# A change to a kernel

A Trainium2 kernel in Tile. Each change is traced through the code before it is run; then its result is given, and at the end why.

## The inputs

The reference program's inputs, by name, type and shape:

~~~text
x: float32 [16, 1024, 32, 32]
L0_conv_w_conv1: float32 [256, 1024]
L0_conv_bn1_s: float32 [256]
L0_conv_bn1_b: float32 [256]
L0_conv_wq: float32 [256, 256]
L0_conv_bnq_s: float32 [256]
L0_conv_bnq_b: float32 [256]
L0_conv_wk: float32 [256, 256]
L0_conv_bnk_s: float32 [256]
L0_conv_bnk_b: float32 [256]
L0_conv_wv: float32 [256, 256]
L0_conv_bnv_s: float32 [256]
L0_conv_bnv_b: float32 [256]
L0_conv_pos_h: float32 [256, 3, 1]
L0_conv_pos_w: float32 [256, 1, 3]
L0_conv_bnatt_s: float32 [256]
L0_conv_bnatt_b: float32 [256]
L0_conv_w_conv3: float32 [1024, 256]
L0_conv_bn3_s: float32 [1024]
L0_conv_bn3_b: float32 [1024]
L1_conv_w1: float32 [256, 1024, 1, 1]
L1_conv_w2: float32 [256, 256, 3, 3]
L1_conv_w3: float32 [1024, 256, 1, 1]
L1_conv_g1: float32 [256]
L1_conv_b1: float32 [256]
L1_conv_m1: float32 [256]
L1_conv_v1: float32 [256]
L1_conv_g2: float32 [256]
L1_conv_b2: float32 [256]
L1_conv_m2: float32 [256]
L1_conv_v2: float32 [256]
L1_conv_g3: float32 [1024]
L1_conv_b3: float32 [1024]
L1_conv_m3: float32 [1024]
L1_conv_v3: float32 [1024]
~~~

## The kernel

This version passes the check below. Parts that the changes do not touch are left out, as marked.

~~~python
from contextlib import ExitStack
import concourse.bass as bass
import concourse.tile as tile
from concourse import mybir
from concourse._compat import with_exitstack
from concourse.ap import AP
F32 = mybir.dt.float32
AF = mybir.ActivationFunctionType
ALU = mybir.AluOpType
AX = mybir.AxisListType
P = 128
B, C, H, W = 16, 1024, 32, 32
HW = H * W
WID = 256
NC = C // P
NW = WID // P
HALF = HW // 2
HROWS = H // 2
KK = 9
HEAD_DIM = 8
EPS = 1e-5
RELU = AF.Relu
CHUNKS = 8
NJ = 4
JROWS = H // NJ
JPIX = JROWS * W
PW = W + 2
HALO = (JROWS + 2) * PW
NPOS = 4
G = P // HEAD_DIM
NH = NW * G
NI = 6
NK = 4
TR = H // 4
TILES = TR * TR
_PARAMS = [
# ... lines 37 to 48 left out
_COL = {}
_NPAR = 0
# ... lines 51 to 53 left out
_NBN = NW + NW + NC
@with_exitstack
def sa_bottleneck_kernel(ctx: ExitStack, tc: tile.TileContext, x, w1t, wqkvt, w3t, u1t, u2t, u3t, params, out):
    nc = tc.nc
    ctx.enter_context(tc.manual_schedule())
    const = ctx.enter_context(tc.tile_pool(name="const", bufs=1))
    wpool = ctx.enter_context(tc.tile_pool(name="wpool", bufs=6))
    xpool = ctx.enter_context(tc.tile_pool(name="xpool", bufs=CHUNKS))
    hpool = ctx.enter_context(tc.tile_pool(name="hpool", bufs=5))
    apool = ctx.enter_context(tc.tile_pool(name="apool", bufs=1))
    ppool = ctx.enter_context(tc.tile_pool(name="ppool", bufs=4))
    zpool = ctx.enter_context(tc.tile_pool(name="zpool", bufs=3))
    psum = ctx.enter_context(tc.tile_pool(name="psum", bufs=4, space=bass.MemoryType.PSUM))
    dram = ctx.enter_context(tc.tile_pool(name="dram", bufs=1, space=bass.MemoryType.DRAM))
    par = const.tile([P, _NPAR], F32, tag="par", name="par")
    nc.scalar.dma_start(par, params)
    uw = dram.tile([NI, 3, P, NW, 2, WID], F32, tag="uw", name="uw")
    ws = dram.tile([2, 2, P, NW, C // 2], F32, tag="ws", name="ws")
    COLUMNS = (1, 3, 2, 4, 0, 5)
    ROWS = ((1, 2), (3, 4), (0, 5))
    queue, pieces, last_use = [], {}, {}
    def source(name, half):
        if name[0] == "U":
            return uw[int(name[1]), half]
        if name in ("w3", "u3"):
            return ws[name == "u3", half]
        if name[1] == "1":
            src = {"w1": w1t, "u1": u1t}[name].rearrange("(c p) n -> p c n", p=P)
            return src[:, half * NC // 2 : (half + 1) * NC // 2]
        at = {"wqk": slice(0, 2 * WID), "wv": slice(2 * WID, 3 * WID)}[name]
        return wqkvt.rearrange("(c p) n -> p c n", p=P)[:, :, at]
    def more_weights():
        if not queue:
            return
        key = name, of, half = queue.pop(0)
        t = wpool.tile([P, HW], F32, tag="w", name=f"{name}{half}_{of[0]}")
        src = source(name, half)
        n, k = src.shape[-1], 1
        for d in src.shape[1:-1]:
            k *= d
        view = t[:, : k * n].rearrange("p (c n) -> p c n", n=n)
        if len(src.shape) == 4:
            view = t.rearrange("p (m j o) -> p m j o", m=NW, j=2)
        if of[1] == 0 and name == "w1":
            for c in range(k):
                nc.sync.dma_start(view[:, c], src[:, c])
        else:
            nc.sync.dma_start(view, src)
        pieces[key] = view
    def done_with(key):
        if last_use[key] == now[0]:
            more_weights()
    now = [0]
    def col(name, j, n=1):
        return par[:, _COL[name] + j : _COL[name] + j + n]
    def bn_block(name):
        return par[:, _COL[name] : _COL[name] + _NBN]
    bn_inv = const.tile([P, _NBN], F32, tag="bn_inv", name="bn_inv")
    bn_sh = const.tile([P, _NBN], F32, tag="bn_sh", name="bn_sh")
    bn_a = const.tile([P, _NBN], F32, tag="bn_a", name="bn_a")
    bn_r = const.tile([P, _NBN], F32, tag="bn_r", name="bn_r")
    bn_t = const.tile([P, _NBN], F32, tag="bn_t", name="bn_t")
# ... lines 116 to 125 left out
    members = const.tile([P, G], F32, tag="members", name="members")
# ... lines 127 to 137 left out
    offsets = const.tile([P, NW, NPOS], F32, tag="offsets", name="offsets")
    pos = const.tile([P, NW, G, NPOS], F32, tag="pos", name="pos")
    for n in range(NW):
        for half, name in enumerate(("L0_conv_pos_h", "L0_conv_pos_w")):
# ... lines 142 to 153 left out
    ones = const.tile([P, P], F32, tag="ones", name="ones")
    nc.gpsimd.memset(ones, 1.0)
    eye = const.tile([P, P], F32, tag="eye", name="eye")
# ... lines 157 to 159 left out
    kp = const.tile([P, NW, H + 2, PW], F32, tag="kp", name="kp")
    nc.gpsimd.memset(kp, 0.0)
    vh = const.tile([P, NW * (H + 2), PW], F32, tag="vh", name="vh")
    scaled = {}
    def load_scaled():
        rooms = vh.rearrange("p r w -> p (r w)"), hpool.tile([P, 2 * HW], F32, tag="h", name="scaled")
        for which, src in enumerate((w3t, u3t)):
            for half in range(2):
                at = rooms[which][:, half * HW :][:, :HW].rearrange("p (n o) -> p n o", n=NW)
                nc.scalar.dma_start(at, src.rearrange("(n p) o -> p n o", p=P)[:, :, halves(half)])
                scaled[which, half] = at
    def clear_hidden():
        nc.gpsimd.memset(vh, 0.0)
    def scale_weights(which):
        scale = (col("L0_conv_bn3_s", 0, NC), bn_inv[:, 2 * NW : 2 * NW + NC])[which]
        row = psum.tile([P, C], F32, tag="ps", name="row")
        diag = ppool.tile([P, 2 * HW], F32, tag="t", name="diag")[:, :C]
        nc.vector.tensor_tensor(
            diag.rearrange("p (o m) -> p o m", m=P),
            eye.unsqueeze(1).to_broadcast([P, NC, P]),
            scale.unsqueeze(2).to_broadcast([P, NC, P]),
            ALU.mult,
        )
        for half in range(2):
            nc.tensor.matmul(row[:, halves(half)], ones, diag[:, halves(half)], start=True, stop=True)
        for half in range(2):
            t = scaled[which, half]
            nc.vector.tensor_tensor(
                t, t, row[:, halves(half)].unsqueeze(1).to_broadcast([P, NW, HALF]), ALU.mult
            )
            nc.sync.dma_start(ws[which, half], t)
    taps = []
    def load_taps():
        n = 3 * WID
        for m, (tag, shape) in enumerate((("e", [P, KK, JPIX]), ("bnv", [P, HEAD_DIM, HALO]))):
            t = apool.tile(shape, F32, tag=tag, name="g").rearrange("p a b -> p (a b)")
            g = [t[:, i * n : (i + 1) * n] for i in range(3)]
            for i in range(3):
                nc.scalar.dma_start(g[i], u2t[m * P : (m + 1) * P, i * n : (i + 1) * n])
            taps.append(g)
    def winograd_weights():
        n = 3 * WID
        one, two, three = (ppool.tile([P, 2 * HW], F32, tag="t", name="g") for _ in range(3))
        def sums(dst, a, s, t0, t1):
            nc.scalar.activation(t0, a[1], AF.Identity, scale=-1 / 6)
            nc.scalar.activation(t1, a[1], AF.Identity, scale=1 / 12)
            nc.vector.tensor_add(s, a[0], a[2])
            for to, op in zip(dst[1:3], (ALU.add, ALU.subtract)):
                nc.vector.scalar_tensor_tensor(to, s, -1 / 6, t0, ALU.mult, op)
            nc.vector.scalar_tensor_tensor(s, a[0], 0.25, a[2], ALU.mult, ALU.add)
            for to, op in zip(dst[3:5], (ALU.add, ALU.subtract)):
                nc.vector.scalar_tensor_tensor(to, s, 1 / 6, t1, ALU.mult, op)
            nc.scalar.activation(dst[0], a[0], AF.Identity, scale=0.25)
            if dst[5] is not None:
                nc.scalar.activation(dst[5], a[2], AF.Identity)
        def along(m, i, row):
            t = hpool.tile([P, 2 * HW], F32, tag="h", name="u")[:, : NI * WID]
            u = t.rearrange("p (j o) -> p j o", j=NI)
            small = three[:, 2 * n :].rearrange("p (j o) -> p j o", o=WID)
            sums(
                [u[:, COLUMNS.index(j)] for j in range(NI)],
                [row[:, j * WID : (j + 1) * WID] for j in range(3)],
                small[:, 0], small[:, 1], one[:, 2 * n : 2 * n + WID],
            )
            nc.sync.dma_start(uw[i, :, :, m].rearrange("k p j o -> p k (j o)"), t.rearrange("p (k n) -> p k n", k=3))
        for m, g in enumerate(taps):
            rows_ = [one[:, :n], one[:, n : 2 * n], two[:, :n], two[:, n : 2 * n], three[:, :n]]
            s = three[:, n : 2 * n]
            t = hpool.tile([P, 2 * HW], F32, tag="h", name="t")
            sums(rows_ + [None], g, s, t[:, :n], t[:, n : 2 * n])
            yield 6.0
            for i, row in enumerate(rows_ + [g[2]]):
                along(m, i, row)
                yield 3.0
    def inside(t, n):
        return t[:, n, 1 : 1 + H, 1 : 1 + W]
    def rows(ap):
        return ap.rearrange("p (r w) -> p r w", w=W)
    def halves(half):
        return slice(half * HALF, (half + 1) * HALF)
    loads, loaded, stored, credits, freed = [], {}, {}, [CHUNKS], []
    def more_loads():
        while credits[0] and loads:
# ... lines 243 to 253 left out
            t = xpool.tile([P, HW], F32, tag="x", name=f"{kind}_{b}_{c}".translate(str.maketrans(" ,", "__", "()")))
            (nc.scalar if kind == "x" and b == 0 else nc.gpsimd).dma_start(t, src)
            loaded[loads.pop(0)] = t
            credits[0] -= 1
    def free(late):
        if late:
            freed.append(1)
            credits[0] += len(freed) - 1
            del freed[1:]
        else:
            credits[0] += 1 + len(freed)
            freed.clear()
        more_loads()
    def piece(name, half):
        return name, owner[now[0], name, half], half
    def reduce_part(c, ps, src, name):
        key = piece(name, c * 2 // NC)
        wt = pieces[key]
        for n in range(NW):
            for half in range(2):
                nc.tensor.matmul(
                    ps[n][:, halves(half)],
                    wt[:, c % (NC // 2), n * P : (n + 1) * P],
                    src[:, halves(half)],
                    start=(c == 0),
                    stop=(c == NC - 1),
                )
        if c % (NC // 2) == NC // 2 - 1:
            done_with(key)
    def two_sums():
        return [psum.tile([P, HW], F32, tag="ps", name="ps") for _ in range(NW)]
    class Expand:
        def __init__(self, name, b, kind, shift):
            self.name, self.b, self.kind, self.shift = name, b, kind, shift
            self.ahead, self.tiles = {}, {}
        def seed(self, o):
            ps = psum.tile([P, HW], F32, tag="ps", name="ps")
            t = self.tiles[o] = loaded.pop((self.kind, self.b, o))
            nc.scalar.activation(ps, t, AF.Identity)
            self.ahead[o] = ps
        def products(self, o):
            key = piece(self.name, o * 2 // NC)
            for half in range(2):
                for n in range(NW):
                    nc.tensor.matmul(
                        self.ahead[o][:, halves(half)],
                        pieces[key][:, n, o % (NC // 2) * P :][:, :P],
                        self.src[:, n, halves(half)],
                        start=False,
                        stop=(n == NW - 1),
                        skip_group_check=True,
                    )
            if o % (NC // 2) == NC // 2 - 1:
                done_with(key)
        def result(self, o, to):
            t = self.tiles.pop(o)
            nc.scalar.activation(t, self.ahead.pop(o), RELU, bias=self.shift(o), scale=1.0)
            nc.scalar.dma_start(to, t)
            return t
    sums = {}
    def expand(name, b):
        if (name, b) not in sums:
            sums[name, b] = (
                Expand(name, b, "s", lambda o: col("L0_conv_bn3_b", o))
                if name == "w3"
                else Expand(name, b, "r", lambda o: bn_sh[:, 2 * NW + o : 2 * NW + o + 1])
            )
        return sums[name, b]
    hidden, projected, attended = {}, {}, {}
    CHUNK, GROUP, RELAY = 3.43, 1.72, 13.0
    def by_quarter(name, b, width, per):
        t = dram.tile([NJ, NW, P * per // HEAD_DIM, width], F32, tag=f"{name}{b}", name=name)
        return t.rearrange("j n c w -> n c j w"), t.rearrange("j n (g d) w -> (j n g) (d w)", d=per)
    def project(b):
        h = hidden.pop(b)
        def conv(which, n):
            ps = psum.tile([P, HW], F32, tag="ps", name="ps")
            name, at = ("wqk", which * WID) if which < 2 else ("wv", 0)
            key, at = piece(name, 0), at + n * P
            for half in range(2):
                for m in range(NW):
                    nc.tensor.matmul(
                        ps[:, halves(half)],
                        pieces[key][:, m, at : at + P],
                        h[:, m, halves(half)],
                        start=(m == 0),
                        stop=(m == NW - 1),
                    )
            if n == NW - 1 and which:
                done_with(key)
            return ps
        def norm(dst, src, name, n, func):
            nc.scalar.activation(
                dst, src, func,
                bias=col(f"L0_conv_{name}_b", n), scale=col(f"L0_conv_{name}_s", n),
            )
        def halo(name, which, func):
            room, backs[name] = by_quarter(name, b, HALO, HEAD_DIM)
            for n in range(NW):
                norm(inside(kp, n), rows(conv(which, n)), name, n, func)
                block = kp[:, n]
                nc.sync.dma_start(
                    room[n], AP(block.tensor, block.offset, [block.ap[0], [JROWS * PW, NJ], [1, HALO]])
                )
                yield CHUNK
        backs = relaid[b] = {}
        q = ppool.tile([P, NW, HW], F32, tag="t", name=f"q_{b}")
        room, backs["q"] = by_quarter("q", b, JPIX, HEAD_DIM)
        for n in range(NW):
            norm(q[:, n, :], conv(0, n), "bnq", n, RELU)
            nc.sync.dma_start(room[n], q[:, n, :].rearrange("p (j w) -> p j w", j=NJ))
            yield CHUNK
        def positions():
            ps = psum.tile([P, HW], F32, tag="ps", name="ps")
            for half in range(2):
                for n in range(NW):
                    nc.tensor.matmul(
                        ps[n * G * NPOS : (n + 1) * G * NPOS, halves(half)],
                        pos[:, n].rearrange("p g t -> p (g t)"),
                        q[:, n, halves(half)],
                        start=True,
                        stop=True,
                    )
            by_offset = q[:, 0, :]
# ... lines 378 to 382 left out
        for n, cost in enumerate(halo("bnk", 1, RELU)):
# ... lines 384 to 392 left out
        for n, cost in enumerate(halo("bnv", 2, AF.Identity)):
# ... lines 394 to 397 left out
    relaid, written, room_for, come = {}, set(), {("qk", 0), ("v", 0)}, {}
    def relay(what, b):
        if not ((what, b) in written and (what, b) in room_for):
            return
        come[what, b] = max(side.vector, side.tensor) if b else side.tensor
        moved, backs = projected.setdefault(b, {}), relaid[b]
        if what == "qk":
            shapes = (("q", "qc", [HEAD_DIM, JPIX]), ("bnk", "bnk", [HEAD_DIM, HALO]), ("pos", "pc", [NPOS, JPIX]))
        else:
            shapes = (("bnv", "bnv", [HEAD_DIM, HALO]),)
        for name, tag, shape in shapes:
            t = apool.tile([P] + shape, F32, tag=tag, name=f"{tag}_{b}")
            nc.gpsimd.dma_start(t.rearrange("p d w -> p (d w)"), backs[name])
            moved[name] = t.rearrange("p d (r w) -> p d r w", w=PW) if shape[1] == HALO else t
    def make_room(what, b):
        room_for.add((what, b))
        relay(what, b)
    def by_row(t):
        return t.rearrange("p d (r w) -> p d r w", w=W)
    def logits(b):
        qc, kc = (projected[b][name] for name in ("q", "bnk"))
        e = apool.tile([P, KK, JPIX], F32, tag="e", name=f"e_{b}")
        for k in range(KK):
            i, j = divmod(k, 3)
            t = ppool.tile([P, HEAD_DIM, JPIX], F32, tag="t", name="prod")
            nc.vector.tensor_tensor(
                by_row(t), by_row(qc), kc[:, :, i : i + JROWS, j : j + W], ALU.mult
            )
            yield 2.3
            nc.vector.tensor_add(t[:, 0:4], t[:, 0:4], t[:, 4:8])
            nc.vector.tensor_add(t[:, 0:2], t[:, 0:2], t[:, 2:4])
            nc.vector.tensor_add(e[:, k, :], t[:, 0], t[:, 1])
            yield 2.4
        pc = projected[b]["pos"]
        by_tap = e.rearrange("p (i j) n -> p i j n", i=3)
        shape = [P, 2, 3, JPIX]
        part = by_tap[:, 0:2]
        nc.vector.tensor_tensor(part, part, pc[:, 0:2].unsqueeze(2).to_broadcast(shape), ALU.add)
        shape = [P, 3, 2, JPIX]
        part = by_tap[:, :, 0:2]
        nc.vector.tensor_tensor(part, part, pc[:, 2:4].unsqueeze(1).to_broadcast(shape), ALU.add)
        yield 3.5
        def tree(op, dst):
            t = ppool.tile([P, 2 * HW], F32, tag="t", name="tree")[:, :HW]
            t = t.rearrange("p (k n) -> p k n", k=4)
            nc.vector.tensor_tensor(t, e[:, 0:4, :], e[:, 4:8, :], op)
            nc.vector.tensor_tensor(t[:, 0:2, :], t[:, 0:2, :], t[:, 2:4, :], op)
            nc.vector.tensor_tensor(dst, t[:, 0, :], t[:, 1, :], op)
            nc.vector.tensor_tensor(dst, dst, e[:, 8, :], op)
        mx = apool.tile([P, JPIX], F32, tag="mx", name="mx")
        tree(ALU.max, mx)
        yield 2.7
        nc.vector.tensor_tensor(e, e, mx.unsqueeze(1).to_broadcast([P, KK, JPIX]), ALU.subtract)
        yield 2.6
        yield None
        nc.scalar.activation(e, e, AF.Exp)
        yield 3.0
        make_room("qk", b + 1)
        se = apool.tile([P, JPIX], F32, tag="mx", name="se")
        tree(ALU.add, se)
        nc.vector.reciprocal(se, se)
        yield 3.9
        weights_of[b] = e, se
    weights_of = {}
    def weighted(b):
        e, se = weights_of.pop(b)
        vc = projected.pop(b)["bnv"]
        acc = ppool.tile([P, HEAD_DIM, JPIX], F32, tag="t", name="acc")
        def term(k, dst):
            i, j = divmod(k, 3)
            nc.vector.tensor_tensor(
                by_row(dst),
                rows(e[:, k, :]).unsqueeze(1).to_broadcast([P, HEAD_DIM, JROWS, W]),
                vc[:, :, i : i + JROWS, j : j + W],
                ALU.mult,
            )
        term(0, acc)
        yield 2.3
        for k in range(1, KK):
            t = ppool.tile([P, HEAD_DIM, JPIX], F32, tag="t", name="term")
            term(k, t)
            nc.vector.tensor_add(acc, acc, t)
            yield 4.6
        nc.vector.tensor_mul(acc, acc, se.unsqueeze(1).to_broadcast([P, HEAD_DIM, JPIX]))
        summed[b], back = by_quarter("a", b, JPIX, HEAD_DIM)
        nc.sync.dma_start(back, acc.rearrange("p d w -> p (d w)"))
        make_room("v", b + 1)
        side.ready[b] = side.vector + 2.3 + RELAY
        fetch_attended()
        yield 2.3
    summed, next_fused = {}, [0]
    def fetch_attended():
        b = next_fused[0]
        if b in summed and b not in attended and b not in relu_done:
            a = attended[b] = hpool.tile([P, NW, HW], F32, tag="h", name=f"a_{b}")
            for n in range(NW):
                nc.sync.dma_start(a[:, n, :].rearrange("p (j w) -> p j w", j=NJ), summed[b][n])
            side.ready[b] = max(side.ready[b], side.tensor + 8.0)
    def finish_attended(b):
        if b in relu_done:
            return
        relu_done.add(b)
        for n in range(NW):
            nc.scalar.activation(
                attended[b][:, n, :], attended[b][:, n, :], RELU,
                bias=col("L0_conv_bnatt_b", n), scale=col("L0_conv_bnatt_s", n),
            )
    relu_done = set()
    def attend(b):
        yield from logits(b)
        yield "v"
        yield from weighted(b)
    forms, form_rooms = {}, {}
    def form_room(b):
        b -= b % NK
        if b not in form_rooms:
            t = dram.tile([NI, 3, P, NK, TILES * NW * 2], F32, tag=f"v{b}", name="v")
            form_rooms[b] = {(i, two): t[i, two] for i in range(NI) for two in range(3)}
        return form_rooms[b]
    def transform(b):
        lines = NW * (H + 2)
        def scaled_sum(to, a, by, b):
            nc.vector.scalar_tensor_tensor(to, a, by, b, ALU.mult, ALU.add)
        def first_two(to, d):
            scaled_sum(to[0], d[2], -4.0, d[4])
            scaled_sum(to[1], d[1], -4.0, d[3])
            nc.vector.tensor_tensor(to[0], to[0], to[1], ALU.add)
            scaled_sum(to[1], to[1], -2.0, to[0])
        def next_two(to, d):
            nc.vector.tensor_tensor(to[0], d[4], d[2], ALU.subtract)
            nc.vector.tensor_tensor(to[1], d[3], d[1], ALU.subtract)
            scaled_sum(to[0], to[1], 2.0, to[0])
            scaled_sum(to[1], to[1], -4.0, to[0])
        def outer_two(to, d):
            for i in range(2):
                scaled_sum(to[i], d[i + 2], -5.0, d[i + 4])
                scaled_sum(to[i], d[i], 4.0, to[i])
        pairs = ((first_two, (1, 2)), (next_two, (3, 4)), (outer_two, (0, 5)))
        t = [ppool.tile([P, 3, TR, lines], F32, tag="t", name="form") for _ in range(2)]
        cols = [AP(vh.tensor, vh.offset + j, [vh.ap[0], [PW, lines], [4, TR]]) for j in range(NI)]
        for make, two in pairs:
            at = [COLUMNS.index(j) for j in two]
            make([t[a // 3][:, a % 3].rearrange("p c l -> p l c") for a in at], cols)
            yield 2.9
        room = form_room(b)
        lines = [u.rearrange("p j c (m r) -> p (j c m) r", m=NW) for u in t]
        for make, two in pairs:
            v = [zpool.tile([P, HW], F32, tag="z", name="v")[:, : 3 * TILES * NW * 2] for _ in two]
            for half in range(2):
                n = 3 * TILES * NW
                make(
                    [u[:, half * n :][:, :n].rearrange("p (l r) -> p l r", r=TR) for u in v],
                    [lines[half][:, :, i : i + 4 * TR - 3 : 4] for i in range(NI)],
                )
            for i, u in zip(two, v):
                u = u.rearrange("p (k n) -> p k n", k=3)
                whole = form_rooms[b - b % NK][i, 0]
                nc.sync.dma_start(
                    AP(
                        whole.tensor, whole[:, b % NK].offset,
                        [[NK * TILES * NW * 2, P], [P * NK * TILES * NW * 2, 3], [1, TILES * NW * 2]],
                    ),
                    u,
                )
            yield 4.5
        forms[b - b % NK] = forms.get(b - b % NK, 0) + 1
        more_loads()
    def winograd_conv(b):
        ys = [hpool.tile([P, NW, HW], F32, tag="h", name=f"y_{b + k}") for k in range(NK)]
        for k in range(NK):
            hidden_one[b + k] = ys[k]
        place = [
            [y.rearrange("p n (r four w) -> p four (n r) w", four=4, w=W)[:, r] for r in range(4)] for y in ys
        ]
        acc, ones, twos, z = {}, {}, {}, {}
        def products(i, two):
            if i not in acc:
                acc[i] = psum.tile([P, 2, NK, NW, TILES], F32, tag="ps", name="ps")
            key = piece(f"U{i}", two)
            v = loaded.pop(("V", b, (i, two))).rearrange("p (k j c m r) -> p j m k r c", k=NK, j=2, c=TR, m=NW)
            for at in range(2):
                start = two == 0 or (two == 2 and at == 1)
                for n in range(NW):
                    for m in range(NW):
                        nc.tensor.matmul(
                            acc[i][:, at, :, n, :],
                            pieces[key][:, m, at, n * P : (n + 1) * P],
                            v[:, at, m],
                            start=(start and m == 0 and n == 0),
                            stop=(m == NW - 1),
                            skip_group_check=True,
                        )
            done_with(key)
            free(False)
        def pair(t):
            return t.rearrange("p (a n) -> p a n", a=2)
        def bank(i, at):
            return acc[i][:, at].rearrange("p k n t -> p (k n t)")
        def copied(i, of, by):
            t = of[i] = zpool.tile([P, HW], F32, tag="z", name="z")
            nc.scalar.activation(t, acc[i].rearrange("p a k n t -> p (a k n t)"), AF.Identity, scale=by)
        def scaled_sum(to, a, by, b):
            nc.vector.scalar_tensor_tensor(to, a, by, b, ALU.mult, ALU.add)
        def along(i):
            nc.vector.tensor_tensor(ones[i], ones[i], twos[i], ALU.subtract)
            t = z[i] = ppool.tile([P, 2 * HW], F32, tag="t", name="z")
            to = t.rearrange("p (n c) -> p c n", c=4)
            d, s = pair(ones[i]), pair(twos[i])
            scaled_sum(to[:, 1], d[:, 1], 2.0, d[:, 0])
            scaled_sum(to[:, 3], d[:, 1], 8.0, d[:, 0])
            scaled_sum(to[:, 2], s[:, 1], 4.0, s[:, 0])
            return 3.4
        def last(i):
            to = z[i].rearrange("p (n c) -> p c n", c=4)
            nc.vector.tensor_tensor(to[:, 0], pair(twos[i])[:, 1], bank(i, 0), ALU.add)
            nc.vector.tensor_tensor(to[:, 3], to[:, 3], bank(i, 1), ALU.add)
            def of_image(i, k):
                return z[i][:, k * NW * HW // 4 :][:, : NW * HW // 4].rearrange("p (l w) -> p l w", w=W)
            if i in (1, 3):
                return 1.4
            if i == 2:
                for k in range(NK):
                    nc.vector.tensor_tensor(place[k][0], of_image(1, k), of_image(2, k), ALU.add)
                    nc.vector.tensor_tensor(place[k][1], of_image(1, k), of_image(2, k), ALU.subtract)
                return 7.0
# ... lines 623 to 634 left out
        for one, two in ROWS:
            for part in range(3):
                for i in (one, two):
# ... lines 638 to 640 left out
                    elif part == 1:
                        copied(i, twos, 1.0)
                        side.other(along(i))
                    else:
                        side.other(last(i))
                    yield CHUNK
    hidden_one = {}
    def finish_winograd(b):
        y = hidden_one[b]
        for n in range(NW):
            nc.scalar.activation(
                y[:, n, :], y[:, n, :], RELU,
                bias=bn_sh[:, NW + n : NW + n + 1], scale=bn_inv[:, NW + n : NW + n + 1],
            )
    class Side:
        def __init__(self):
            self.tensor = self.vector = 20.0
            self.jobs, self.ready = [], {}
        def add(self, b):
            self.jobs.append({"b": b, "parts": attend(b), "needs": "qk", "waits": False})
        def first(self, b, parts, at):
            place = sum("at" in job for job in self.jobs)
            self.jobs.insert(place, {"b": b, "parts": parts, "at": at})
        def begins(self):
            job = self.jobs[0]
            if "at" in job:
                return max(self.vector, job["at"])
            what = job["needs"], job["b"]
            return max(self.vector + 0.5 * job["waits"], come[what] + RELAY if what in come else 1e6)
        def step(self):
            job = self.jobs[0]
            waits = job.get("waits")
            self.vector = self.begins() - (0.5 if waits else 0.0)
            if waits:
                self.tensor = max(self.tensor, self.vector + 0.5)
                self.vector = self.tensor
                job["waits"] = False
            cost = next(job["parts"], "end")
            if cost == "end":
                self.jobs.remove(job)
            elif cost == "v":
                job["needs"] = cost
            elif cost is None:
                job["waits"] = job["b"] > 0
            else:
                self.vector += cost
        def run(self):
            while self.jobs and self.begins() < self.tensor:
                self.step()
        def passes(self, us, leave=True):
            self.tensor += us
            if leave:
                self.run()
        def other(self, us):
            self.vector = max(self.vector, self.tensor) + us
        def finish(self, b):
            while any(job["b"] == b for job in self.jobs):
                self.step()
        def until(self, us):
            self.tensor = max(self.tensor, us)
            self.run()
    side = Side()
    stages = []
    for text in (
# ... lines 705 to 708 left out
    ):
        for word in text.split():
            b, _, of = word[1:].partition(":")
            for letter in "CQV" if word[0] == "P" else word[0]:
                kind = {"C": "conv1", "Q": "qk", "V": "v", "F": "fused", "W": "wino", "U": "u3"}[letter]
                stages.append((kind, int(b), [int(o) for o in of] or range(NC)))
    def weights_of_stage(kind, b, of):
        if kind == "conv1":
            return [("w1", half) for half in range(2)]
# ... lines 718 to 729 left out
    for at, (kind, b, of) in enumerate(stages):
        for name, half in weights_of_stage(kind, b, of):
# ... lines 732 to 747 left out
    def first_conv(b):
        ps = two_sums()
        for c in range(NC):
            reduce_part(c, ps, loaded.pop(("x", b, c)), "w1")
            free(False)
            if c == NC - 1:
                h = hidden[b] = hpool.tile([P, NW, HW], F32, tag="h", name=f"h_{b}")
                for n in range(NW):
                    nc.scalar.activation(
                        h[:, n, :], ps[n], RELU, bias=col("L0_conv_bn1_b", n), scale=col("L0_conv_bn1_s", n)
                    )
            yield CHUNK
    def hidden_rows(n):
        return vh[:, n * (H + 2) + 1 :][:, :H, 1 : 1 + W]
    def fused(b, then):
# ... lines 763 to 768 left out
        following = [(conv3, o) for o in range(2, NC)] + then
        done, ps = {}, None
        for o in range(NC + 1):
            if o < NC:
                conv3.products(o)
                room = stored[b, o] = dram.tile([P, HW], F32, tag=f"r{b}_{o}", name="r")
                done[o] = conv3.result(o, room)
                if o < len(following):
                    into, which = following[o]
                    into.seed(which)
                yield CHUNK
            if o:
                ps = ps or two_sums()
                reduce_part(o - 1, ps, done.pop(o - 1), "u1")
                free(True)
                if o == NC:
                    for n in range(NW):
                        nc.scalar.activation(
                            hidden_rows(n), rows(ps[n]), RELU,
                            bias=bn_sh[:, n : n + 1], scale=bn_inv[:, n : n + 1],
                        )
                    side.first(None, transform(b), side.tensor + CHUNK + 2.5)
                yield CHUNK
    def last_sum(b, of, then):
        last = expand("u3", b)
        last.src = hidden_one[b]
        following = [(last, o) for o in of[2:]] + then
        for at, o in enumerate(of):
            last.products(o)
            if at < len(following):
                into, which = following[at]
                into.seed(which)
            last.result(o, out[b, o * P : (o + 1) * P, :])
            free(True)
            yield CHUNK
    def seeds(at):
        if at < len(stages):
            kind, b, of = stages[at]
            if kind in ("fused", "u3"):
                return [(expand("w3" if kind == "fused" else "u3", b), o) for o in of[:2]]
        return []
    hooks = {}
    def run(at):
        now[0] = at
        kind, b, of = stages[at]
        then = seeds(at + 1)
        for after in stages[at : at + 3]:
            if after[0] == "fused":
                next_fused[0] = after[1]
                break
        fetch_attended()
        if kind == "fused":
            parts, count = fused(b, then), 2 * NC
        elif kind == "u3":
            parts, count = last_sum(b, of, then), len(of)
        elif kind == "conv1":
            parts, count = first_conv(b), NC
        elif kind == "qk":
            parts, count = projections.setdefault(b, project(b)), 5
        elif kind == "v":
            parts, count = projections[b], 2
        else:
            while any("at" in job for job in side.jobs):
                side.step()
            parts, count = winograd_conv(b), 18
        alone = kind not in ("fused", "u3")
        for part in range(count):
            if alone and then and part >= count - 2 and kind != "wino":
                into, which = then[part - count + 2]
                if which not in into.ahead and which not in into.tiles:
                    into.seed(which)
            if made:
                finish_winograd(made.pop(0))
            cost = next(parts)
            if part == 0 and kind == "fused" and stages[at + 1][0] == "fused":
                next_fused[0] = stages[at + 1][1]
            fetch_attended()
            side.passes(cost, leave=kind != "wino")
            if kind != "wino":
                for c in list(attended):
                    if side.ready[c] + 8 < side.tensor:
                        finish_attended(c)
            if (kind, b, part) in hooks:
                hooks[kind, b, part]()
        if kind == "wino":
            following = then or seeds(at + 2)
            following[0][0].seed(following[0][1])
            finish_winograd(b)
            made.extend(range(b + 1, b + NK))
            if then:
                following[1][0].seed(following[1][1])
                finish_winograd(made.pop(0))
    made = []
    def at_first():
        more_loads()
        load_taps()
        load_scaled()
        for _ in range(4):
            more_weights()
        side.first(None, winograd_weights(), 24.0)
        hooks["v", 0, 0] = lambda: scale_weights(0)
        hooks["v", 0, 1] = lambda: scale_weights(1)
        hooks["conv1", 2, 0] = clear_hidden
    at_first()
    for at in range(len(stages)):
        run(at)
def kernel(**inputs):
# ... lines 876 to 881 left out
    def columns(v):
        v = v.reshape(-1, P, v.size // v.shape[0])
        return v.transpose(1, 0, 2).reshape(P, -1)
# ... lines 885 to 896 left out
    for name, v in layout.items():
        v = _np.ascontiguousarray(v)
        arrays[f"in_{name}_dram"] = v
        args.append(
            nc.dram_tensor(f"in_{name}_dram", v.shape, _mybir.dt.from_np(v.dtype), kind="ExternalInput").ap()
        )
    args.append(nc.dram_tensor("out_0_dram", (B, C, HW), _mybir.dt.float32, kind="ExternalOutput").ap())
# ... lines 904 to 908 left out
~~~

## The check

Each version is built for the chip and then run in the instruction-level simulator with its race detector on. The run must end, and the outputs must be finite and agree with the reference within bounds. A version can fail by a data race, a semaphore race, a deadlock, NaN or inf, wrong values, a read of memory that it has not written, or a refusal by the build. The simulator fills memory that was never written with NaN and refuses most reads of bytes that still belong to an earlier tile. Tile gives a tile its slot at its first write; tiles of one tag take their slots in the order in which the code first writes them, while other ready work may be reordered; a deadlock over slots is found when the kernel is built.

## Change 1, to the kernel above

~~~diff
--- before.py
+++ after.py
@@ -61,7 +61,7 @@
     xpool = ctx.enter_context(tc.tile_pool(name="xpool", bufs=CHUNKS))
     hpool = ctx.enter_context(tc.tile_pool(name="hpool", bufs=5))
     apool = ctx.enter_context(tc.tile_pool(name="apool", bufs=1))
-    ppool = ctx.enter_context(tc.tile_pool(name="ppool", bufs=4))
+    ppool = ctx.enter_context(tc.tile_pool(name="ppool", bufs=2))
     zpool = ctx.enter_context(tc.tile_pool(name="zpool", bufs=3))
     psum = ctx.enter_context(tc.tile_pool(name="psum", bufs=4, space=bass.MemoryType.PSUM))
     dram = ctx.enter_context(tc.tile_pool(name="dram", bufs=1, space=bass.MemoryType.DRAM))
@@ -173,7 +173,7 @@
     def scale_weights(which):
         scale = (col("L0_conv_bn3_s", 0, NC), bn_inv[:, 2 * NW : 2 * NW + NC])[which]
         row = psum.tile([P, C], F32, tag="ps", name="row")
-        diag = ppool.tile([P, 2 * HW], F32, tag="t", name="diag")[:, :C]
+        diag = zpool.tile([P, HW], F32, tag="z", name="diag")
         nc.vector.tensor_tensor(
             diag.rearrange("p (o m) -> p o m", m=P),
             eye.unsqueeze(1).to_broadcast([P, NC, P]),
@@ -199,7 +199,8 @@
             taps.append(g)
     def winograd_weights():
         n = 3 * WID
-        one, two, three = (ppool.tile([P, 2 * HW], F32, tag="t", name="g") for _ in range(3))
+        first, second = (ppool.tile([P, 4 * HW], F32, tag="t", name="g") for _ in range(2))
+        one, two, three = first[:, : 2 * HW], first[:, 2 * HW :], second[:, : 2 * HW]
         def sums(dst, a, s, t0, t1):
             nc.scalar.activation(t0, a[1], AF.Identity, scale=-1 / 6)
             nc.scalar.activation(t1, a[1], AF.Identity, scale=1 / 12)
@@ -224,8 +225,7 @@
             nc.sync.dma_start(uw[i, :, :, m].rearrange("k p j o -> p k (j o)"), t.rearrange("p (k n) -> p k n", k=3))
         for m, g in enumerate(taps):
             rows_ = [one[:, :n], one[:, n : 2 * n], two[:, :n], two[:, n : 2 * n], three[:, :n]]
-            s = three[:, n : 2 * n]
-            t = hpool.tile([P, 2 * HW], F32, tag="h", name="t")
+            s, t = three[:, n : 2 * n], second[:, 2 * HW :]
             sums(rows_ + [None], g, s, t[:, :n], t[:, n : 2 * n])
             yield 6.0
             for i, row in enumerate(rows_ + [g[2]]):
@@ -320,7 +320,7 @@
             )
         return sums[name, b]
     hidden, projected, attended = {}, {}, {}
-    CHUNK, GROUP, RELAY = 3.43, 1.72, 13.0
+    CHUNK, RELAY, EXP, LATE = 3.43, 13.0, 3.0, 30.0
     def by_quarter(name, b, width, per):
         t = dram.tile([NJ, NW, P * per // HEAD_DIM, width], F32, tag=f"{name}{b}", name=name)
         return t.rearrange("j n c w -> n c j w"), t.rearrange("j n (g d) w -> (j n g) (d w)", d=per)
@@ -357,7 +357,7 @@
                 )
                 yield CHUNK
         backs = relaid[b] = {}
-        q = ppool.tile([P, NW, HW], F32, tag="t", name=f"q_{b}")
+        q = hpool.tile([P, NW, HW], F32, tag="h", name=f"q_{b}")
         room, backs["q"] = by_quarter("q", b, JPIX, HEAD_DIM)
         for n in range(NW):
             norm(q[:, n, :], conv(0, n), "bnq", n, RELU)
@@ -417,17 +417,20 @@
     def logits(b):
         qc, kc = (projected[b][name] for name in ("q", "bnk"))
         e = apool.tile([P, KK, JPIX], F32, tag="e", name=f"e_{b}")
-        for k in range(KK):
-            i, j = divmod(k, 3)
-            t = ppool.tile([P, HEAD_DIM, JPIX], F32, tag="t", name="prod")
-            nc.vector.tensor_tensor(
-                by_row(t), by_row(qc), kc[:, :, i : i + JROWS, j : j + W], ALU.mult
-            )
-            yield 2.3
-            nc.vector.tensor_add(t[:, 0:4], t[:, 0:4], t[:, 4:8])
-            nc.vector.tensor_add(t[:, 0:2], t[:, 0:2], t[:, 2:4])
-            nc.vector.tensor_add(e[:, k, :], t[:, 0], t[:, 1])
-            yield 2.4
+        t = ppool.tile([P, 2, HEAD_DIM, JPIX], F32, tag="t", name="prod")
+        for k in range(0, KK, 2):
+            of = min(2, KK - k)
+            for two in range(of):
+                i, j = divmod(k + two, 3)
+                nc.vector.tensor_tensor(
+                    by_row(t[:, two]), by_row(qc), kc[:, :, i : i + JROWS, j : j + W], ALU.mult
+                )
+            yield 2.3 * of
+            u = t[:, :of]
+            nc.vector.tensor_add(u[:, :, 0:4], u[:, :, 0:4], u[:, :, 4:8])
+            nc.vector.tensor_add(u[:, :, 0:2], u[:, :, 0:2], u[:, :, 2:4])
+            nc.vector.tensor_add(e[:, k : k + of, :], u[:, :, 0], u[:, :, 1])
+            yield 2.3 * of
         pc = projected[b]["pos"]
         by_tap = e.rearrange("p (i j) n -> p i j n", i=3)
         shape = [P, 2, 3, JPIX]
@@ -437,24 +440,19 @@
         part = by_tap[:, :, 0:2]
         nc.vector.tensor_tensor(part, part, pc[:, 2:4].unsqueeze(1).to_broadcast(shape), ALU.add)
         yield 3.5
-        def tree(op, dst):
-            t = ppool.tile([P, 2 * HW], F32, tag="t", name="tree")[:, :HW]
-            t = t.rearrange("p (k n) -> p k n", k=4)
-            nc.vector.tensor_tensor(t, e[:, 0:4, :], e[:, 4:8, :], op)
-            nc.vector.tensor_tensor(t[:, 0:2, :], t[:, 0:2, :], t[:, 2:4, :], op)
-            nc.vector.tensor_tensor(dst, t[:, 0, :], t[:, 1, :], op)
-            nc.vector.tensor_tensor(dst, dst, e[:, 8, :], op)
         mx = apool.tile([P, JPIX], F32, tag="mx", name="mx")
-        tree(ALU.max, mx)
+        nc.vector.tensor_reduce(mx, e.rearrange("p k n -> p n k"), AX.X, ALU.max)
         yield 2.7
         nc.vector.tensor_tensor(e, e, mx.unsqueeze(1).to_broadcast([P, KK, JPIX]), ALU.subtract)
         yield 2.6
-        yield None
-        nc.scalar.activation(e, e, AF.Exp)
-        yield 3.0
+        yield lambda: nc.scalar.activation(e, e, AF.Exp)
         make_room("qk", b + 1)
         se = apool.tile([P, JPIX], F32, tag="mx", name="se")
-        tree(ALU.add, se)
+        t = zpool.tile([P, 4, JPIX], F32, tag="z", name="tree")
+        nc.vector.tensor_add(t, e[:, 0:4, :], e[:, 4:8, :])
+        nc.vector.tensor_add(t[:, 0:2, :], t[:, 0:2, :], t[:, 2:4, :])
+        nc.vector.tensor_add(se, t[:, 0, :], t[:, 1, :])
+        nc.vector.tensor_add(se, se, e[:, 8, :])
         nc.vector.reciprocal(se, se)
         yield 3.9
         weights_of[b] = e, se
@@ -462,7 +460,8 @@
     def weighted(b):
         e, se = weights_of.pop(b)
         vc = projected.pop(b)["bnv"]
-        acc = ppool.tile([P, HEAD_DIM, JPIX], F32, tag="t", name="acc")
+        both = ppool.tile([P, 2, HEAD_DIM, JPIX], F32, tag="t", name="acc")
+        acc, t = both[:, 0], both[:, 1]
         def term(k, dst):
             i, j = divmod(k, 3)
             nc.vector.tensor_tensor(
@@ -474,7 +473,6 @@
         term(0, acc)
         yield 2.3
         for k in range(1, KK):
-            t = ppool.tile([P, HEAD_DIM, JPIX], F32, tag="t", name="term")
             term(k, t)
             nc.vector.tensor_add(acc, acc, t)
             yield 4.6
@@ -533,22 +531,21 @@
                 scaled_sum(to[i], d[i + 2], -5.0, d[i + 4])
                 scaled_sum(to[i], d[i], 4.0, to[i])
         pairs = ((first_two, (1, 2)), (next_two, (3, 4)), (outer_two, (0, 5)))
-        t = [ppool.tile([P, 3, TR, lines], F32, tag="t", name="form") for _ in range(2)]
+        t = ppool.tile([P, 4 * HW], F32, tag="t", name="form")[:, : NI * TR * lines]
+        t = t.rearrange("p (j c l) -> p j c l", j=NI, c=TR)
         cols = [AP(vh.tensor, vh.offset + j, [vh.ap[0], [PW, lines], [4, TR]]) for j in range(NI)]
         for make, two in pairs:
             at = [COLUMNS.index(j) for j in two]
-            make([t[a // 3][:, a % 3].rearrange("p c l -> p l c") for a in at], cols)
+            make([t[:, a].rearrange("p c l -> p l c") for a in at], cols)
             yield 2.9
         room = form_room(b)
-        lines = [u.rearrange("p j c (m r) -> p (j c m) r", m=NW) for u in t]
+        t = t.rearrange("p j c (m r) -> p (j c m) r", m=NW)
         for make, two in pairs:
-            v = [zpool.tile([P, HW], F32, tag="z", name="v")[:, : 3 * TILES * NW * 2] for _ in two]
-            for half in range(2):
-                n = 3 * TILES * NW
-                make(
-                    [u[:, half * n :][:, :n].rearrange("p (l r) -> p l r", r=TR) for u in v],
-                    [lines[half][:, :, i : i + 4 * TR - 3 : 4] for i in range(NI)],
-                )
+            v = [zpool.tile([P, HW], F32, tag="z", name="v")[:, : NI * TILES * NW] for _ in two]
+            make(
+                [u.rearrange("p (l r) -> p l r", r=TR) for u in v],
+                [t[:, :, i : i + 4 * TR - 3 : 4] for i in range(NI)],
+            )
             for i, u in zip(two, v):
                 u = u.rearrange("p (k n) -> p k n", k=3)
                 whole = form_rooms[b - b % NK][i, 0]
@@ -570,6 +567,7 @@
             [y.rearrange("p n (r four w) -> p four (n r) w", four=4, w=W)[:, r] for r in range(4)] for y in ys
         ]
         acc, ones, twos, z = {}, {}, {}, {}
+        room = ppool.tile([P, 4 * HW], F32, tag="t", name="z")
         def products(i, two):
             if i not in acc:
                 acc[i] = psum.tile([P, 2, NK, NW, TILES], F32, tag="ps", name="ps")
@@ -600,8 +598,8 @@
             nc.vector.scalar_tensor_tensor(to, a, by, b, ALU.mult, ALU.add)
         def along(i):
             nc.vector.tensor_tensor(ones[i], ones[i], twos[i], ALU.subtract)
-            t = z[i] = ppool.tile([P, 2 * HW], F32, tag="t", name="z")
-            to = t.rearrange("p (n c) -> p c n", c=4)
+            z[i] = room[:, (i + 1) % 2 * 2 * HW :][:, : 2 * HW]
+            to = z[i].rearrange("p (n c) -> p c n", c=4)
             d, s = pair(ones[i]), pair(twos[i])
             scaled_sum(to[:, 1], d[:, 1], 2.0, d[:, 0])
             scaled_sum(to[:, 3], d[:, 1], 8.0, d[:, 0])
@@ -655,37 +653,53 @@
     class Side:
         def __init__(self):
             self.tensor = self.vector = 20.0
-            self.jobs, self.ready = [], {}
+            self.jobs, self.firsts, self.exp, self.ready = [], [], None, {}
         def add(self, b):
-            self.jobs.append({"b": b, "parts": attend(b), "needs": "qk", "waits": False})
-        def first(self, b, parts, at):
-            place = sum("at" in job for job in self.jobs)
-            self.jobs.insert(place, {"b": b, "parts": parts, "at": at})
+            self.jobs.append({"b": b, "parts": attend(b), "needs": "qk", "at": 0.0})
+        def first(self, parts, at, late):
+            self.firsts.append({"parts": parts, "at": at, "late": late})
         def begins(self):
-            job = self.jobs[0]
-            if "at" in job:
-                return max(self.vector, job["at"])
-            what = job["needs"], job["b"]
-            return max(self.vector + 0.5 * job["waits"], come[what] + RELAY if what in come else 1e6)
+            other, at = None, 1e6
+            if self.jobs:
+                other = self.jobs[0]
+                what = other["needs"], other["b"]
+                at = max(self.vector, other["at"], come[what] + RELAY if what in come else 1e6)
+                if self.exp:
+                    at = max(at, self.exp[0] + EXP)
+            if self.firsts:
+                job = self.firsts[0]
+                if job.get("begun") or self.vector > job["late"] or max(self.vector, job["at"]) < at:
+                    return job, max(self.vector, job["at"])
+            return other, at
         def step(self):
-            job = self.jobs[0]
-            waits = job.get("waits")
-            self.vector = self.begins() - (0.5 if waits else 0.0)
-            if waits:
-                self.tensor = max(self.tensor, self.vector + 0.5)
-                self.vector = self.tensor
-                job["waits"] = False
+            job, self.vector = self.begins()
+            if self.exp and ("needs" in job or self.exp[0] < self.tensor):
+                self.fire()
             cost = next(job["parts"], "end")
             if cost == "end":
-                self.jobs.remove(job)
+                (self.jobs if "needs" in job else self.firsts).remove(job)
+            elif "needs" not in job:
+                job["begun"] = True
+                self.vector += cost
             elif cost == "v":
                 job["needs"] = cost
-            elif cost is None:
-                job["waits"] = job["b"] > 0
+            elif callable(cost):
+                self.exp = self.vector, cost
+                if job["b"] == 0:
+                    self.fire()
             else:
                 self.vector += cost
+        def fire(self):
+            at, exp = self.exp
+            exp()
+            self.exp = None
+            self.jobs[0]["at"] = max(at, self.tensor) + EXP
         def run(self):
-            while self.jobs and self.begins() < self.tensor:
+            while True:
+                if self.exp and self.exp[0] < self.tensor:
+                    self.fire()
+                if self.begins()[1] >= self.tensor:
+                    return
                 self.step()
         def passes(self, us, leave=True):
             self.tensor += us
@@ -695,6 +709,12 @@
             self.vector = max(self.vector, self.tensor) + us
         def finish(self, b):
             while any(job["b"] == b for job in self.jobs):
+                if self.exp and not self.firsts:
+                    self.tensor = max(self.tensor, self.exp[0])
+                    self.fire()
+                self.step()
+        def finish_firsts(self):
+            while self.firsts:
                 self.step()
         def until(self, us):
             self.tensor = max(self.tensor, us)
@@ -782,12 +802,13 @@
                 reduce_part(o - 1, ps, done.pop(o - 1), "u1")
                 free(True)
                 if o == NC:
+                    side.finish_firsts()
                     for n in range(NW):
                         nc.scalar.activation(
                             hidden_rows(n), rows(ps[n]), RELU,
                             bias=bn_sh[:, n : n + 1], scale=bn_inv[:, n : n + 1],
                         )
-                    side.first(None, transform(b), side.tensor + CHUNK + 2.5)
+                    side.first(transform(b), side.tensor + CHUNK + 6.0, side.tensor + LATE)
                 yield CHUNK
     def last_sum(b, of, then):
         last = expand("u3", b)
@@ -828,8 +849,7 @@
         elif kind == "v":
             parts, count = projections[b], 2
         else:
-            while any("at" in job for job in side.jobs):
-                side.step()
+            side.finish_firsts()
             parts, count = winograd_conv(b), 18
         alone = kind not in ("fused", "u3")
         for part in range(count):
@@ -865,7 +885,7 @@
         load_scaled()
         for _ in range(4):
             more_weights()
-        side.first(None, winograd_weights(), 24.0)
+        side.first(winograd_weights(), 24.0, 0.0)
         hooks["v", 0, 0] = lambda: scale_weights(0)
         hooks["v", 0, 1] = lambda: scale_weights(1)
         hooks["conv1", 2, 0] = clear_hidden
~~~

### Trace

1. The diff, hunk by hunk.
- `ppool`: 4 slots become 2.
- `diag`: from tag "t" to `zpool` tag "z", `[P, HW]`.
- `winograd_weights`: two `[P, 4 * HW]` tiles are cut into `one`, `two`, `three`, and scratch `t` leaves `hpool`.
- Constants: `GROUP` goes, `EXP` and `LATE` come.
- `q`: from `ppool` to `hpool` tag "h" (5 slots).
- `logits`: one `[P, 2, HEAD_DIM, JPIX]` tile works on taps in pairs; the max becomes `tensor_reduce`; the exp is yielded as a lambda; the sum tree moves to tag "z".
- `weighted`: `acc` and `t` are halves of one tile.
- `transform`: one tile instead of two, and one `make` call over both halves.
- `winograd_conv`: the `z[i]` are halves of `room`.
- `Side`: separate `firsts`, `exp`, `fire`, `finish_firsts`; `fused`, `run` and `at_first` follow.

2. Space. Tag "t" was 4 slots of 2048 fp32 = 8 KiB, 32 KiB in all. It is now 2 slots of 4096 fp32 = 16 KiB, 32 KiB again. "z" stays at 1024 fp32: `diag` has 1024, `tree` 4 × 256 = 1024, `v` 6 × 64 × 2 = 768. `q` is 2 × 1024, equal to the other "h" tiles. No total grows.

3. `winograd_weights`, n = 768. `one` and `two` are the halves of `first`; `three` is `second[:, :2048]` and `t` is `second[:, 2048:]`. Scratch uses `t[:, :1536]`, `s` is `three[:, 768:1536]`, `small` is `three[:, 1536:]` = 512 = 2 × 256, and the last scratch is `one[:, 1536:1792]`. Nothing overlaps. Both "t" slots are held throughout. Can `logits` of image 0 ask for one in the middle? The job is added with late = 0.0 and `self.vector` starts at 20.0, so `self.vector > job["late"]` always picks it until it ends. `q` and `diag` no longer use the tag. Closed.

4. `logits`. k = 0: of = 2, taps 0 and 1 go into `t[:, 0]` and `t[:, 1]`. Sums go 8 to 4 to 2 to 1 along axis 2, and `e[:, 0:2, :]` receives `[P, 2, 256]`. k = 4: taps 4 and 5. k = 8: of = 1, `e[:, 8:9, :]` receives `u[:, :, 0]` of shape `[P, 1, 256]`. All nine rows of `e` are written before the position terms. The second half of `t` is not read at k = 8. In-place operands coincide exactly, and later rewrites of `t` are tracked by the tile dependencies.

5. The max. `e.rearrange("p k n -> p n k")` is `[P, 256, 9]`, and reducing X leaves `[P, 256]`, the shape of `mx`. The Trainium skill's VectorE page lists `tensor_reduce` as a free-axis reduction at 1× mode, so the op is legal on SBUF fp32. Whether the positional order `AX.X, ALU.max` matches the builder cannot be settled from the printed lines; it remains a small risk. `se` takes the single "mx" slot after the subtract has read `mx`, in vector order.

6. The lazy exp. Can the sum tree be emitted before it? `step` runs `if self.exp and ("needs" in job or ...): self.fire()` before `next(job["parts"])`, so the next part of the same job always follows the exp. Job 0 fires at once. `fire` uses `self.jobs[0]`, which is still the yielding job, since it has not ended and is removed only on "end". An exp left pending over a wino stage leaves its readers unemitted too. Values and order hold.

7. `weighted`. `both` holds `acc` and `t`; term k = 1 writes `both[:, 1]`, is added, and k = 2 rewrites it; k = 8 is last. `acc` is then scaled and sent out. One slot is used. Since `prod` of the same image is finished, at most one live "t" tile belongs to the job, apart from an outgoing `acc` whose DMA needs no later instruction.

8. `transform`. 6 × 8 × 68 = 3264 of 4096 elements. The strides of j, c, m are 544, 68, 34, so `(j c m)` merges into 96 lines of step 34. Source slice i = 5 covers 5 to 33, in steps of 4, inside 34. The output has 96 × 8 = 768; the first 48 lines are the old half 0. The DMA layout is unchanged. A slot cycle? Once begun, `job.get("begun")` keeps the transform in front, so it needs one slot beside the job's one. Two suffice.

9. Overwriting `vh`. Could a later `fused` write `hidden_rows` before the delayed transform is emitted? `side.finish_firsts()` stands before those activations at o == NC, and again before `winograd_conv`. `finish_firsts` may step an attention job on the way, but only one with its `come` entry set; otherwise that candidate stands at 1e6 and the transform is chosen. V loads therefore still see the completed forms.

10. `room`. Index `(i + 1) % 2`: i = 1 → half 0, 2 → 1, 3 → 0, 4 → 1, 0 → 1, 5 → 0. Each pair of `ROWS` takes distinct halves. `last(2)` reads z[1] and z[2] before `along(3)` and `along(4)` on the same engine, with tile dependencies on the bytes. The branches for i = 4, 0, 5 are left out. Side jobs do not run during wino (`leave=kind != "wino"`), so `room` plus a suspended `prod` or `both` fits two slots.

11. Tag "z" in wino: ones[1], ones[2], twos[1] fill three slots. `along(1)` ends the use of ones[1], twos[2] takes it, and the `last` calls free the rest. The `tree` tile and `diag` have no interleaved user that needs a later instruction: `tree` is consumed within one step, and `diag` is read by two matmuls emitted at once.

12. Tag "h" with `q` added. At the start: `scaled`, h_0, q_0 and passing u tiles; these fit five, and one former scratch tile is gone. Ordinary running: h, q, the current and the fetched `a`, four. After wino the four `ys` stay until their u3 stages. Is a projection with its h and q emitted while too many `ys` live? That depends on the stage text, lines 705 to 708, which is left out. This would be a slot deadlock, but no printed line establishes it.

13. Other callers. `side.first` has two printed callers, both with the new signature; `side.add` keeps its own. `GROUP` has no printed use.

14. Weighing. No certain fault was found in the printed lines. Possible faults are the "h" slots around the u3 stages (a deadlock at build) and the reduce call (a refusal). The riskiest new access is the delayed read of `vh` by `transform`, closed by `side.finish_firsts()` before the `hidden_rows` activations. The forecast is a pass, with the "h" count as the main doubt.

Verdict before the run: it passes the check (chance of passing: 73 in 100).

### Result

The version passed the check.

## Why change 1 passed

A near version deadlocked:

~~~text
DeadlockException: Deadlock detected!
Tile z_2688 (needed by I-2689, InstTensorScalarPtr from kernel.py::597) is waiting for a slot of tag 't' of pool 'ppool' (bufs=2); all of that tag's slots are held by prod_2258, z_2669.
Tile r_1_0_2775 (needed by I-2776, InstDMACopy from kernel.py::255) is waiting for a slot of tag 'x' of pool 'xpool' (bufs=8); all of that tag's slots are held by r_0_0_2588, r_0_1_2602, r_0_2_2635, r_0_3_2650, r_0_4_2664, r_0_5_2683, r_0_6_2702, r_0_7_2720.
If the tiles on a line above must be live at the same time, raise bufs= for their tag or give some of them another tag.
  line 925, in kernel: with _tile.TileContext(nc) as tc:
~~~

From that version to this one:

~~~diff
--- before.py
+++ after.py
@@ -567,5 +567,6 @@
             [y.rearrange("p n (r four w) -> p four (n r) w", four=4, w=W)[:, r] for r in range(4)] for y in ys
         ]
-        acc, ones, twos, z, rooms = {}, {}, {}, {}, []
+        acc, ones, twos, z = {}, {}, {}, {}
+        room = ppool.tile([P, 4 * HW], F32, tag="t", name="z")
         def products(i, two):
             if i not in acc:
@@ -598,7 +599,5 @@
         def along(i):
             nc.vector.tensor_tensor(ones[i], ones[i], twos[i], ALU.subtract)
-            if i % 2 == (i > 0):
-                rooms.append(ppool.tile([P, 4 * HW], F32, tag="t", name="z"))
-            z[i] = rooms[-1][:, (i % 2 == (i == 0)) * 2 * HW :][:, : 2 * HW]
+            z[i] = room[:, (i + 1) % 2 * 2 * HW :][:, : 2 * HW]
             to = z[i].rearrange("p (n c) -> p c n", c=4)
             d, s = pair(ones[i]), pair(twos[i])
~~~

The tightest place is tag `"t"` during `winograd_conv`: `ppool` has 2 slots, and `leave=kind != "wino"` stops side jobs there, so a suspended `prod` can keep one slot until the stage ends.

The near version took rooms inside `along(i)`. Its test `i % 2 == (i > 0)` is true for i = 1, 3, 0 and also 5, so the last pair of `ROWS`, (0, 5), took two rooms. `z[0]` stays live until `last(0)`, emitted in part 2, after `along(5)` in part 1.

The message shows `z_2688` waiting while `prod_2258` and `z_2669` hold both slots. Likely these are `z[5]` and `z[0]`: the 15 ids between the last `scaled_sum` on `z_2669` and `z_2688` fit one weight load, one `r` load (`r_0_5_2683`) and one copy, each with an id for its tile as well, 8 matmuls and one subtract. The waiting `r_1_0_2775` is likely a knock-on.

The new line `room = ppool.tile([P, 4 * HW], ...)` makes one tile per call, and `(i + 1) % 2` gives 0 and 5 halves 1 and 0. One `prod` and one `room` fit two slots. The deciding rule, that a waiting tile needs a free slot of its tag, comes from the message and the stated check. The build found the cycle, so no program reached a chip.

The trace in hindsight. The forecast was right. Step 10 decided it: `room` gives each pair of `ROWS` distinct halves, and with one suspended `prod` fills exactly two slots. It says that "the branches for i = 4, 0, 5 are left out", so reuse of the halves after `last(4)` rested on unseen lines; the pass settles that for the simulator.

Step 11 says that "the `last` calls free the rest". False for `ones[2]`: its last printed reader is `along(2)`; the printed `last` reads `twos`, not `ones`. Three slots still suffice. Its part 0 copies rest on left-out lines.

The pass also settles step 5's argument order for the reduce and step 12's `"h"` count, which rested on the left-out stage text. The recounted sizes 4096, 3264, 768 and 96 hold.

To carry over. When a pool is cut to two slots and small tiles become halves of a larger one, evaluate the allocating condition for every index in real loop order, and count the tile of any side job suspended across that stage.
